# Attention pipeline: q/k duplication moved from ScalarE copies to SP-queue DMAs, and the row maxima stored as one DMA-loaded row in place of eight masked rows

A Trainium2 kernel in raw Bass, reviewed for correctness before it was run.

## The reference

~~~python
import numpy as np
import jax
import jax.numpy as jnp
def _softmax(x, axis=-1):
    return jax.nn.softmax(x, axis=axis)
def _gelu(x):
    return jax.nn.gelu(x, approximate=True)
def _silu(x):
    return jax.nn.silu(x)
def _sigmoid(x):
    return jax.nn.sigmoid(x)
def _layernorm(x, axis=-1, eps=1e-05):
    m = jnp.mean(x, axis=axis, keepdims=True)
    v = jnp.var(x, axis=axis, keepdims=True)
    return (x - m) / jnp.sqrt(v + eps)
def _scatter_add(tgt, idx, src, axis=0):
    return tgt.at[idx].add(src)
def _segment_sum(src, seg, n):
    return jax.ops.segment_sum(src, seg, n)
kernel_name = 'mk_lm_tower_d1_tok_ids512_r4_483175'
def setup_inputs(seed: int=0):
    np.random.seed(seed)
    _w = jnp.asarray
    def _rec_inputs():
        import jax
        import jax.numpy as jnp
        _rk = jax.random.key(seed)
        x = jax.random.randint(jax.random.fold_in(_rk, 1), (2, 1024), 0, 125, jnp.int32)
        return x
    x = _rec_inputs()
    def _L0_tok_setup():
        import jax, jax.numpy as jnp
        import numpy as np
        VOCAB = 125
        DIM = 128
        CONTEXT = 2
        GROUPS = DIM // 4
        key = jax.random.key(seed)
        k1, k2, k3 = jax.random.split(key, 3)
        y = jax.random.randint(k1, (64, 512), 0, VOCAB, dtype=jnp.int64)
        emb_table = jax.random.normal(k2, (VOCAB, DIM), dtype=jnp.float32)
        conv_w = jax.random.normal(k3, (DIM, DIM // GROUPS, CONTEXT), dtype=jnp.float32) * 0.1
        return {'y': y, 'emb_table': emb_table, 'conv_w': conv_w}
    _L0_tok_all = _L0_tok_setup()
    _L0_tok_in = {k: v for k, v in _L0_tok_all.items() if k in ('emb_table', 'conv_w')}
    del _L0_tok_all
    def _L0_attn_setup():
        import jax, jax.numpy as jnp
        import numpy as np
        DIM = 128
        HEADS = 8
        DIM_HEAD = 64
        INNER = HEADS * DIM_HEAD
        key = jax.random.key(seed)
        kx, kq, kk, kv, ko = jax.random.split(key, 5)
        x = jax.random.normal(kx, (2, 1024, DIM), dtype=jnp.float32)
        lim = float(np.sqrt(6.0 / (DIM + INNER)))
        Wq = jax.random.uniform(kq, (INNER, DIM), minval=-lim, maxval=lim, dtype=jnp.float32)
        Wk = jax.random.uniform(kk, (INNER, DIM), minval=-lim, maxval=lim, dtype=jnp.float32)
        Wv = jax.random.uniform(kv, (INNER, DIM), minval=-lim, maxval=lim, dtype=jnp.float32) * 0.67
        lim_o = float(np.sqrt(6.0 / (INNER + DIM)))
        Wo = jax.random.uniform(ko, (DIM, INNER), minval=-lim_o, maxval=lim_o, dtype=jnp.float32) * 0.67
        return {'x': x, 'Wq': Wq, 'Wk': Wk, 'Wv': Wv, 'Wo': Wo}
    _L0_attn_all = _L0_attn_setup()
    _L0_attn_in = {k: v for k, v in _L0_attn_all.items() if k in ('Wq', 'Wk', 'Wv', 'Wo')}
    del _L0_attn_all
    def _L0_ffn_setup():
        import jax, jax.numpy as jnp
        import numpy as np
        MICRO_BATCHES = 2
        TOP_K = 2
        D = 128
        E = 8
        B, S = (8, 2048)
        key = jax.random.key(seed)
        ks = jax.random.split(key, 12)
        s = 0.02
        return {'x': jax.random.normal(ks[0], (B, S, D), dtype=jnp.float32), 'ln_g': jnp.ones((D,), jnp.float32), 'ln_b': jnp.zeros((D,), jnp.float32), 'attn_w': jax.random.normal(ks[1], (D, D), jnp.float32) * s, 'attn_b': jnp.zeros((D,), jnp.float32), 'gate_w': jax.random.normal(ks[2], (E, D), jnp.float32) * s, 'fc1_w': jax.random.normal(ks[3], (E, 4 * D, D), jnp.float32) * s, 'fc1_b': jnp.zeros((E, 4 * D), jnp.float32), 'fc2_w': jax.random.normal(ks[4], (E, D, 4 * D), jnp.float32) * s, 'fc2_b': jnp.zeros((E, D), jnp.float32), 'next_w': jax.random.normal(ks[5], (D, D), jnp.float32) * s, 'next_b': jnp.zeros((D,), jnp.float32)}
    _L0_ffn_all = _L0_ffn_setup()
    _L0_ffn_in = {k: v for k, v in _L0_ffn_all.items() if k in ('ln_g', 'ln_b', 'attn_w', 'attn_b', 'gate_w', 'fc1_w', 'fc1_b', 'fc2_w', 'fc2_b', 'next_w', 'next_b')}
    del _L0_ffn_all
    return {'x': x, 'L0_tok_emb_table': _L0_tok_in['emb_table'], 'L0_tok_conv_w': _L0_tok_in['conv_w'], 'L0_attn_Wq': _L0_attn_in['Wq'], 'L0_attn_Wk': _L0_attn_in['Wk'], 'L0_attn_Wv': _L0_attn_in['Wv'], 'L0_attn_Wo': _L0_attn_in['Wo'], 'L0_ffn_ln_g': _L0_ffn_in['ln_g'], 'L0_ffn_ln_b': _L0_ffn_in['ln_b'], 'L0_ffn_attn_w': _L0_ffn_in['attn_w'], 'L0_ffn_attn_b': _L0_ffn_in['attn_b'], 'L0_ffn_gate_w': _L0_ffn_in['gate_w'], 'L0_ffn_fc1_w': _L0_ffn_in['fc1_w'], 'L0_ffn_fc1_b': _L0_ffn_in['fc1_b'], 'L0_ffn_fc2_w': _L0_ffn_in['fc2_w'], 'L0_ffn_fc2_b': _L0_ffn_in['fc2_b'], 'L0_ffn_next_w': _L0_ffn_in['next_w'], 'L0_ffn_next_b': _L0_ffn_in['next_b']}
def reference(x, L0_tok_emb_table, L0_tok_conv_w, L0_attn_Wq, L0_attn_Wk, L0_attn_Wv, L0_attn_Wo, L0_ffn_ln_g, L0_ffn_ln_b, L0_ffn_attn_w, L0_ffn_attn_b, L0_ffn_gate_w, L0_ffn_fc1_w, L0_ffn_fc1_b, L0_ffn_fc2_w, L0_ffn_fc2_b, L0_ffn_next_w, L0_ffn_next_b):
    import jax
    import jax.numpy as jnp
    def _L0_tok_ref(y, emb_table, conv_w):
        import jax, jax.numpy as jnp
        import numpy as np
        VOCAB = 125
        DIM = 128
        CONTEXT = 2
        GROUPS = DIM // 4
        mask = y >= 0
        emb = emb_table[jnp.clip(y, 0)] * mask[..., None].astype(emb_table.dtype)
        x = jnp.transpose(emb, (0, 2, 1))
        x = jnp.pad(x, ((0, 0), (0, 0), (CONTEXT - 1, 0)))
        out = jax.lax.conv_general_dilated(x, conv_w, window_strides=(1,), padding='VALID', dimension_numbers=('NCH', 'OIH', 'NCH'), feature_group_count=GROUPS)
        out = jnp.transpose(out, (0, 2, 1))
        return jax.nn.relu(out)
    def _L0_attn_ref(x, Wq, Wk, Wv, Wo):
        import jax, jax.numpy as jnp
        import numpy as np
        DIM = 128
        HEADS = 8
        DIM_HEAD = 64
        INNER = HEADS * DIM_HEAD
        scale = DIM_HEAD ** (-0.5)
        b, n, _ = x.shape
        def proj(W):
            t = jnp.einsum('bnc,ec->bne', x, W)
            return t.reshape(b, n, HEADS, DIM_HEAD).transpose(0, 2, 1, 3)
        q, k, v = (proj(Wq), proj(Wk), proj(Wv))
        dots = jnp.einsum('bhqd,bhkd->bhqk', q, k) * scale
        attn = jax.nn.softmax(dots, axis=-1)
        out = jnp.einsum('bhqk,bhkd->bhqd', attn, v)
        out = out.transpose(0, 2, 1, 3).reshape(b, n, INNER)
        out = jnp.einsum('bne,ce->bnc', out, Wo)
        return out + x
    def _L0_ffn_ref(x, ln_g, ln_b, attn_w, attn_b, gate_w, fc1_w, fc1_b, fc2_w, fc2_b, next_w, next_b):
        import jax, jax.numpy as jnp
        import numpy as np
        MICRO_BATCHES = 2
        TOP_K = 2
        D = 128
        E = 8
        B, S = (8, 2048)
        b, s, d = x.shape
        xf = x.reshape(b * s, d)
        mu = jnp.mean(xf, axis=-1, keepdims=True)
        var = jnp.var(xf, axis=-1, keepdims=True)
        normed = (xf - mu) / jnp.sqrt(var + 1e-05) * ln_g + ln_b
        x_attn = normed @ attn_w.T + attn_b + xf
        logits = x_attn @ gate_w.T
        _scores, _indices = jax.lax.top_k(logits, TOP_K)
        e = fc1_w.shape[0]
        t = b * s // (MICRO_BATCHES * e)
        tok = x_attn.reshape(MICRO_BATCHES, e, t, d)
        h = jnp.einsum('meti,ehi->meth', tok, fc1_w) + fc1_b[None, :, None, :]
        h = jax.nn.gelu(h, approximate=False)
        y = jnp.einsum('meth,edh->metd', h, fc2_w) + fc2_b[None, :, None, :]
        yf = y.reshape(b * s, d)
        out = jax.nn.gelu(yf @ next_w.T + next_b, approximate=False)
        return out.reshape(b, s, d)
    h = _L0_tok_ref(x, L0_tok_emb_table, L0_tok_conv_w)
    h = h + _L0_attn_ref(_layernorm(h, axis=-1), L0_attn_Wq, L0_attn_Wk, L0_attn_Wv, L0_attn_Wo)
    h = h + _L0_ffn_ref(_layernorm(h, axis=-1), L0_ffn_ln_g, L0_ffn_ln_b, L0_ffn_attn_w, L0_ffn_attn_b, L0_ffn_gate_w, L0_ffn_fc1_w, L0_ffn_fc1_b, L0_ffn_fc2_w, L0_ffn_fc2_b, L0_ffn_next_w, L0_ffn_next_b)
    return h
_drawn_inputs = setup_inputs
def setup_inputs(seed=0):
    import zlib
    import numpy as np
    out = dict(_drawn_inputs(seed))
    spreads = {'L0_ffn_ln_g': (1.0, 0.6),
     'L0_ffn_ln_b': (0.0, 0.8),
     'L0_ffn_attn_b': (0.0, 0.8),
     'L0_ffn_fc1_b': (0.0, 0.8),
     'L0_ffn_fc2_b': (0.0, 0.8),
     'L0_ffn_next_b': (0.0, 0.8)}
    factors = {'L0_attn_Wq': 3.886,
     'L0_attn_Wk': 3.827,
     'L0_ffn_attn_w': 8.0,
     'L0_ffn_fc1_w': 8.0,
     'L0_ffn_fc2_w': 8.0,
     'L0_ffn_next_w': 5.117}
    for name, (base, spread) in spreads.items():
        noise = np.random.default_rng([zlib.crc32(name.encode()), seed]).standard_normal(out[name].shape)
        drawn = base * np.exp(spread * noise) if base else spread * noise
        out[name] = jnp.asarray(drawn.astype(out[name].dtype))
    for name, factor in factors.items():
        out[name] = (out[name] * factor).astype(out[name].dtype)
    return out
~~~

## The kernel before

This version passed the check below.

Parts that the change does not touch are left out, as marked.

~~~python
from contextlib import ExitStack
import concourse.bass as bass
from concourse import mybir
F32 = mybir.dt.float32
F32R = mybir.dt.float32r
BF16 = mybir.dt.bfloat16
I32 = mybir.dt.int32
ALU = mybir.AluOpType
ACT = mybir.ActivationFunctionType
AX = mybir.AxisListType
C = 128
B, S = 2, 1024
HEADS, D = 8, 64
PAIRS = HEADS // 2
STEPS = B * PAIRS
CHUNK = 128
NCH = B * S // CHUNK
KCH = S // CHUNK
GROUP = 4
NG = NCH // GROUP
E, HID = 8, 512
HC = HID // 128
TAPS = 2
EPS = 1e-5
SCALE = float(D) ** -0.5
BANK = 512
SLOTS = 3
POOL_ADDS = 4
MAXES = [("max", h, qc) for h in range(2) for qc in range(KCH)]
MAXES_IN = (0, 2, 3, 3, 2, 2, 2, 2)
assert sum(MAXES_IN) == len(MAXES)
PROLOGUE = ([(("q",), -2), (("k",), -2)] + [(item, -1) for item in MAXES]
            + [(("rows",), -1), (("q",), -1), (("k",), -1)])
def step_order(prepare):
    order = []
    for kc in range(KCH):
# ... lines 37 to 44 left out
ITEMS = len([i for i in step_order(True) if i[0] != "pv"])
assert ITEMS % SLOTS == 0
def numbered(prepare=True):
    n = 0
    for item in step_order(prepare):
# ... lines 50 to 56 left out
def slot_of(n):
    return (len(PROLOGUE) + n) % SLOTS
def target(item, s):
    return s + {"q": 2, "k": 2, "max": 1, "rows": 1}.get(item[0], 0)
def parity(item, p):
    return 1 - p if item[0] in ("max", "rows") else p
def adds_before_reuse(kc):
    return kc - 1 if kc < 2 else max(kc - 2, 1)
def build(nc, x, emb, conv_w, wq, wk, wv, wo, ln_g, ln_b, attn_w, attn_b,
          fc1_w, fc1_b, fc2_w, fc2_b, next_w, next_b, out):
    VOCAB = emb.shape[0]
    with ExitStack() as ctx:
        def sem(name):
            return ctx.enter_context(nc.semaphore(name))
        def sb(name, shape, dt=F32, scope=ctx):
            return scope.enter_context(nc.sbuf_tensor(name, shape, dt))
        slots = [ctx.enter_context(nc.psum_tensor(f"slot{i}", [128, 2 * BANK], F32)) for i in range(SLOTS)]
        acc_o = ctx.enter_context(nc.psum_tensor("acc_o", [128, 2 * BANK], F32))
        def bank(k):
            t = slots[k // 2] if k < 2 * SLOTS else acc_o
            return t[:, (k % 2) * BANK:(k % 2 + 1) * BANK]
        ident = sb("ident", [128, 128])
        ones32 = sb("ones32", [128, 32])
        iota_i = sb("iota_i", [128, 1], I32)
        iota_f = sb("iota_f", [128, 1])
        eps = sb("eps", [128, 1])
        group_mask = sb("group_mask", [128, 32])
        chunk_mask = sb("chunk_mask", [KCH, KCH, CHUNK], BF16)
        woT = sb("woT", [128, PAIRS, C])
        small = sb("small", [128, 2 * C + 43])
        next_b_row = sb("next_b_row", [128, C])
        stats = sb("stats", [128, GROUP, 6])
        mv = sb("mv", [128, GROUP, 2])
        std = sb("std", [128, GROUP])
        rstd = sb("rstd", [128, GROUP])
        residual = sb("residual", [128, NCH, C])
        attn_out = sb("attn_out", [128, STEPS, S])
        v_all = sb("v_all", [128, STEPS, KCH, 2 * D])
        with ExitStack() as front:
# ... lines 96 to 104 left out
            raw_bias = sb("raw_bias", [43, C], F32, front)
        with ExitStack() as att:
            sums = [sb(f"sums{h}", [128, S], F32, att) for h in range(2)]
            den_sb = sb("den_sb", [128, BANK], F32, att)
            den_flat = sb("den_flat", [128, 2 * S // 128], F32, att)
            inv_flat = sb("inv_flat", [128, 2 * S // 128], F32, att)
            inv_sb = sb("inv_sb", [128, S], F32, att)
            o_sb = sb("o_sb", [128, S], F32, att)
            wqk = sb("wqk", [C, PAIRS, 2, 2 * D], F32, att)
            xR = sb("xR", [C, B * S], F32R, att)
            xL = sb("xL", [C, B * S], F32R, att)
            w_stR = sb("w_stR", [C, 2, 2 * D], F32R, att)
            w_stL = sb("w_stL", [C, 2, 2 * D], F32R, att)
            q_full = [[sb(f"q_full{p}{h}", [128, S], F32R, att) for h in range(2)] for p in range(2)]
            q_max = [[sb(f"q_max{p}{h}", [128, S], F32R, att) for h in range(2)] for p in range(2)]
            k_round = [[sb(f"k_round{p}{h}", [128, S], F32R, att) for h in range(2)] for p in range(2)]
            k_rest = [[sb(f"k_rest{p}{h}", [128, S], F32R, att) for h in range(2)] for p in range(2)]
            v_st = [sb(f"v_st{p}", [128, KCH, 2 * D], F32, att) for p in range(2)]
            probs = [[sb(f"probs{h}{i}", [128, S], F32, att) for i in range(2)] for h in range(2)]
            maxes = [sb(f"maxes{h}", [128, KCH], F32, att) for h in range(2)]
        fc1T = sb("fc1T", [128, E, HC, C])
        fc2T = sb("fc2T", [128, E, HC, C])
        normed2 = sb("normed2", [128, NCH, C])
        h1n = sb("h1n", [128, NCH, C])
        normT = [sb(f"normT{i}", [128, BANK]) for i in range(2)]
        xaT = sb("xaT", [C, B * S])
        hidT = [sb(f"hidT{i}", [128, HC, B * CHUNK]) for i in range(2)]
        yT = [sb(f"yT{i}", [C, B * CHUNK]) for i in range(2)]
        z_pre = [sb(f"z_pre{i}", [128, B, C]) for i in range(2)]
        z_act = [sb(f"z_act{i}", [128, B, C]) for i in range(2)]
# ... lines 135 to 138 left out
        PAD = 2 * NCH * C
# ... lines 140 to 144 left out
        FCN = E * HC * C
# ... lines 146 to 153 left out
        out_stored = [sem("out_stored_even"), sem("out_stored_odd")]
        zeroed, consts_made = sem("zeroed"), sem("consts_made")
        iota_cast, onehot_made, diag_made = sem("iota_cast"), sem("onehot_made"), sem("diag_made")
        turned, tables_sb, folded_ready, folded_sb = sem("turned"), sem("tables_sb"), sem("folded_ready"), sem("folded_sb")
        weights_sb, wv_rest, small_sb = sem("weights_sb"), sem("wv_rest"), sem("small_sb")
        conv_filled, h0_made, residual_made = sem("conv_filled"), sem("h0_made"), sem("residual_made")
        xt_filled, x_rounded, x_rest = sem("xt_filled"), sem("x_rounded"), sem("x_rest")
        v_filled, v_even_sb, v_odd_sb = sem("v_filled"), sem("v_even_sb"), sem("v_odd_sb")
        ln_stats, ln_aggr, ln_std, ln_rstd, ln_out = (sem(n) for n in ("ln_stats", "ln_aggr", "ln_std", "ln_rstd", "ln_out"))
        pads_made = sem("pads_made")
        filled = sem("filled")
        pv_done = sem("pv_done")
        exped = sem("exped")
        rounded = sem("rounded")
        doubled = sem("doubled")
        split = sem("split")
        maxed = sem("maxed")
        rows_made = sem("rows_made")
        summed = [sem("summed_a"), sem("summed_b")]
        den_copied = sem("den_copied")
        o_copied = sem("o_copied")
        den_spread = sem("den_spread")
        inverted = sem("inverted")
        inv_stored = sem("inv_stored")
        inv_loaded = sem("inv_loaded")
        normalised = sem("normalised")
        w_staged = sem("w_staged")
        v_staged = sem("v_staged")
# ... lines 182 to 186 left out
        def release(item, s):
            kind, v = item[0], target(item, s)
            if kind == "exp":
                return exped, s * 2 * KCH + (2 * item[1] + item[2] + 1)
            if kind in "qk":
                return split, v * 4 + (2 if kind == "q" else 4)
            if kind == "max":
                return maxed, v * 2 * KCH + (KCH * item[1] + item[2] + 1)
            if kind == "rows":
                return rows_made, v * 2 + 2
            return den_copied, s + 1
        inv_dram = nc.dram_tensor("inv_scratch", [128, 2 * S // 128], F32, kind="Internal").ap()
        out_d = out.rearrange("b (e p) c -> e p b c", p=CHUNK)
        block = ctx.enter_context(nc.Block())
        @block.sync
        def _(sp):
            for b in range(B):
                sp.dma_start(ids[:, b * S:(b + 1) * S], x[b:b + 1, :].partition_broadcast(VOCAB)
                             .rearrange("p a n -> p (a n)")).then_inc(ids_loaded, 16)
            sp.dma_start(raw_w[:, 2], wv.rearrange("(r p) c -> p r c", p=128)).then_inc(w_loaded, 16)
            sp.dma_start(raw_wo, wo.rearrange("c (r e) -> c r e", e=128)).then_inc(w_loaded, 16)
            sp.dma_start(raw_small[:, 0, :], attn_w).then_inc(small_loaded, 16)
            sp.dma_start(raw_small[:, 1, :], next_w).then_inc(small_loaded, 16)
            sp.dma_start(raw_bias[0:32, :], fc1_b.rearrange("e (r p) -> (e r) p", p=128)).then_inc(small_loaded, 16)
            sp.dma_start(raw_bias[32:40, :], fc2_b).then_inc(small_loaded, 16)
            for i, vec in enumerate((ln_g, ln_b, attn_b)):
                sp.dma_start(raw_bias[40 + i:41 + i, :], vec.rearrange("(a c) -> a c", a=1)).then_inc(small_loaded, 16)
            sp.dma_start(next_b_row[:, :], next_b.rearrange("(a c) -> a c", a=1).partition_broadcast(128)
                         .rearrange("p a c -> p (a c)")).then_inc(small_loaded, 16)
            def spread(s):
                sp.wait_ge(den_copied, s + 1)
                sp.dma_start(den_flat[:, :], den_sb[0:128:32, :]).then_inc(den_spread, 16)
                sp.wait_ge(inverted, s + 1)
                sp.dma_start(inv_dram[:, :], inv_flat[:, :]).then_inc(inv_stored, 16)
                sp.wait_ge(inv_stored, s * 16 + 16)
                for h in range(2):
                    sp.dma_start(inv_sb[h * D:(h + 1) * D, :],
                                 inv_dram[h * 64:(h + 1) * 64, :].rearrange("(a p) n -> a (p n)", a=1)
                                 .partition_broadcast(D).rearrange("p a n -> p (a n)")).then_inc(inv_loaded, 16)
            spread(0)
            with sp.Fori(1, STEPS - 2, 2) as it:
                spread(it)
                spread(it + 1)
            sp.wait_ge(v_staged, STEPS)
            for e in range(0, E, 2):
                sp.dma_start(raw_fc1[:, e:e + 2], fc1_w[e:e + 2].rearrange("e (r p) c -> p e r c", p=128)).then_inc(fc_loaded, 16)
                sp.dma_start(raw_fc2[:, e:e + 2], fc2_w[e:e + 2].rearrange("e d (r c) -> d e r c", c=C)).then_inc(fc_loaded, 16)
            spread(STEPS - 1)
            for e in range(E):
                sp.wait_ge(out_made, e + 1)
                sp.dma_start(out_d[e], out_sb[e % 2][:, :, :]).then_inc(out_stored[e % 2], 16)
            for stored in out_stored:
                sp.wait_ge(stored, 16 * E // 2)
        @block.tensor
        def _(pe):
# ... lines 242 to 256 left out
            pe.wait_ge(tables_sb, 2)
            pe.matmul(bank(7)[0:VOCAB, 0:TAPS * C], embT[:, :], convT[:, :], start=True, stop=True).then_inc(folded_ready, 1)
            pe.wait_ge(small_loaded, 16 * 8)
            for i in range(2):
# ... lines 261 to 277 left out
            for g in range(NG):
# ... lines 279 to 291 left out
                for j in range(GROUP):
                    t = g * GROUP + j
                    if t >= 4:
                        pe.wait_ge((v_even_sb, v_odd_sb)[t % 2], (t - 4) // 2 + 1)
                    rows = slice(t * CHUNK, (t + 1) * CHUNK)
                    for i, (xs, ws) in enumerate(((xR, wvR), (xL, wvR), (xR, wvL))):
                        last = pe.matmul(bank(4 + t % 4), xs[:, rows], ws[:, :], start=(i == 0), stop=(i == 2))
                    last.then_inc(v_filled, 1)
            def prep_item(item, slot, p, v, token0):
                kind = item[0]
                if kind in "qk":
                    if kind == "q":
                        pe.wait_ge(w_staged, v * 2 + 2)
                    w = "qk".index(kind)
                    for half in range(2):
                        cols = bass.ds(token0 + half * BANK, BANK)
                        for i, (ws, xs) in enumerate(((w_stR, xR), (w_stL, xR), (w_stR, xL))):
                            last = pe.matmul(slot[:, half * BANK:(half + 1) * BANK], ws[:, w, :], xs[:, cols],
                                             start=(i == 0), stop=(i == 2))
                elif kind == "max":
                    _, h, qc = item
                    if h == 0 and qc == 0:
                        pe.wait_ge(doubled, v * 4 + 2)
                        pe.wait_ge(split, v * 4 + 4)
                    for half in range(2):
                        cols = slice(half * BANK, (half + 1) * BANK)
                        last = pe.matmul(slot[:, cols], q_full[p][h][:, qc * CHUNK:(qc + 1) * CHUNK],
                                         k_round[p][h][:, cols], start=True, stop=True)
                else:
                    pe.wait_ge(maxed, v * 2 * KCH + 2 * KCH)
                    for h in range(2):
                        last = pe.transpose(slot[0:KCH, h * BANK:h * BANK + CHUNK], maxes[h][:, :], ident[:, :])
                last.then_inc(filled, 1)
            def pe_step(s, p, prepare, s_is_first=False):
                token0 = (((s + 2) // PAIRS) % B) * S if prepare else 0
                if s_is_first:
                    earlier = PROLOGUE
                else:
                    earlier = [(i, s - 1) for i, n in numbered(True) if n is not None]
                emptied = [release(i, es) for i, es in earlier[-SLOTS:]]
                for item, n in numbered(prepare):
                    if n is None:
                        kc = item[1]
                        pe.wait_ge(exped, s * 2 * KCH + (2 * kc + 2))
                        if kc == 0:
                            pe.wait_ge(v_staged, s + 1)
                            if not s_is_first:
                                pe.wait_ge(o_copied, s)
                        for half in range(2):
                            cols = slice(half * BANK, (half + 1) * BANK)
                            for h in range(2):
                                last = pe.matmul(acc_o[h * D:(h + 1) * D, cols], v_st[p][:, kc, h * D:(h + 1) * D],
                                                 probs[h][kc % 2][:, cols], start=(kc == 0), stop=(kc == KCH - 1))
                        last.then_inc(pv_done, 1)
                        continue
                    slot = slots[slot_of(n)]
                    pe.wait_ge(*emptied[n])
                    emptied.append(release(item, s))
                    if item[0] == "exp":
                        _, kc, h = item
                        if kc == 0:
                            pe.wait_ge(doubled, s * 4 + 4)
                            pe.wait_ge(rows_made, s * 2 + (h + 1))
                        keys = slice(kc * CHUNK, (kc + 1) * CHUNK)
                        for i, (ks, qs) in enumerate(((k_round, q_full), (k_rest, q_max))):
                            for half in range(2):
                                cols = slice(half * BANK, (half + 1) * BANK)
                                last = pe.matmul(slot[:, cols], ks[p][h][:, keys], qs[p][h][:, cols],
                                                 start=(i == 0), stop=(i == 1))
                        last.then_inc(filled, 1)
                    elif item[0] == "den":
                        for h in range(2):
                            pe.wait_ge(summed[h], (s + 1) * (KCH - 1))
                        for h in range(2):
                            for half in range(2):
                                quad = 32 * (2 * h + half)
                                last = pe.matmul(slot[quad:quad + 32, 0:BANK], ones32[:, :],
                                                 sums[h][:, half * BANK:(half + 1) * BANK], start=True, stop=True)
                        last.then_inc(filled, 1)
                    else:
                        prep_item(item, slot, parity(item, p), target(item, s), token0)
            pe.wait_ge(v_even_sb, NCH // 2)
            pe.wait_ge(v_odd_sb, NCH // 2)
            pe.wait_ge(pads_made, 1)
            emptied = []
            for n, (item, s) in enumerate(PROLOGUE):
                if n >= SLOTS:
                    pe.wait_ge(*emptied[n - SLOTS])
                emptied.append(release(item, s))
                prep_item(item, slots[n % SLOTS], target(item, s) % 2, target(item, s), 0)
# ... lines 382 to 426 left out
            def hidden(e):
# ... lines 428 to 431 left out
                if e >= SLOTS:
                    pe.wait_ge(hid_made, HC * (e - SLOTS + 1))
                toks = xaT[:, :].rearrange("c (b n) -> c b n", b=B)[:, :, e * CHUNK:(e + 1) * CHUNK]
                slot = slots[e % SLOTS][:, :].rearrange("p (r b n) -> p r b n", r=HC, b=B)
# ... lines 436 to 461 left out
        def _(act):
# ... lines 463 to 466 left out
            for w in range(2):
                act.wait_ge(turned, 2 + w)
                src = bank(1 + w).rearrange("c (r n) -> c r n", n=128)
                act.copy(wqk[:, :, w, :], src).then_inc(weights_sb, 1)
            act.wait_ge(turned, 4)
            act.copy(wvR[:, :], bank(3)).then_inc(weights_sb, 2)
            act.wait_ge(turned, 5)
            act.copy(woT[:, :, :], bank(4).rearrange("p (r c) -> p r c", c=C)).then_inc(weights_sb, 2)
            def ln_sqrt(n):
                act.wait_ge(ln_aggr, GROUP * (n + 1))
# ... lines 477 to 484 left out
            for g in range(NG):
                ln_sqrt(g)
                act.wait_ge(xt_filled, g + 1)
                act.copy(xR[:, g * BANK:(g + 1) * BANK], bank(2 + g % 2)).then_inc(x_rounded, 1)
                if g + 2 < NG:
                    relu(g + 2)
                for j in range(0, GROUP, 2):
                    b, kc = divmod(g * GROUP + j, KCH)
                    act.wait_ge(v_filled, g * GROUP + j + 1)
                    act.copy(v_all[:, b * PAIRS:(b + 1) * PAIRS, kc, :],
                             bank(4 + j).rearrange("p (r d) -> p r d", r=PAIRS)).then_inc(v_even_sb, 1)
            def act_item(item, count, slot, p, s, first):
                kind = item[0]
                if kind == "exp":
                    _, kc, h = item
                    act.wait_ge(filled, count)
                    if not (first and kc < 2):
                        act.wait_ge(pv_done, s * KCH + (kc - 1))
                        act.wait_ge(summed[h], s * (KCH - 1) + adds_before_reuse(kc))
                    act.activation(probs[h][kc % 2][:, :], slot[:, :], ACT.Exp, scale=SCALE).then_inc(exped, 1)
                elif kind in "qk":
                    act.wait_ge(filled, count)
                    for h in range(2):
                        act.copy((q_full if kind == "q" else k_round)[p][h][0:D, :],
                                 slot[h * D:(h + 1) * D, :]).then_inc(rounded, 1)
                elif kind == "den":
                    act.wait_ge(pv_done, s * KCH + KCH)
                    if not first:
                        act.wait_ge(normalised, s)
                    act.copy(o_sb[:, :], acc_o[:, :]).then_inc(o_copied, 1)
                    act.wait_ge(filled, count)
                    act.copy(den_sb[:, :], slot[:, 0:BANK]).then_inc(den_copied, 1)
            def second_copies(kind, p, v):
                act.wait_ge(rounded, v * 4 + (2 if kind == "q" else 4))
                for h in range(2):
                    if kind == "q":
                        act.copy(q_max[p][h][0:D, :], q_full[p][h][0:D, :].bitcast(F32)).then_inc(doubled, 1)
                    else:
                        act.copy(k_round[p][h][D:128, :], k_round[p][h][0:D, :].bitcast(F32)).then_inc(doubled, 1)
            def act_step(s, p, prepare, first=False):
                for item, n in numbered(prepare):
                    if prepare and item == ("exp", 1, 0):
                        second_copies("k", 1 - p, s + 1)
                    if prepare and item == ("pv", 3):
                        second_copies("q", 1 - p, s + 1)
                    if n is not None:
                        act_item(item, item_count(s, n), slots[slot_of(n)], parity(item, p), s, first)
            act.wait_ge(pads_made, 1)
            for n, (item, s) in enumerate(PROLOGUE):
                act_item(item, n + 1, slots[n % SLOTS], target(item, s) % 2, s, True)
                if n == 1:
                    second_copies("k", 0, 0)
                    second_copies("q", 0, 0)
            act_step(0, 0, True, first=True)
            with act.Fori(1, STEPS - 2, 2) as it:
                act_step(it, 1, True)
                act_step(it + 1, 0, True)
            act_step(STEPS - 1, 1, False)
            def fct_copy(k):
                act.wait_ge(fct_filled, k + 1)
                if k == 0:
                    act.wait_ge(normalised, STEPS)
                act.copy(fc1T[:, k // 2, :, :], bank(k % 4).rearrange("p (r c) -> p r c", c=C)).then_inc(fct_even_sb, 1)
            def norm_t(g):
                act.wait_ge(nt_filled, g + 1)
# ... lines 550 to 552 left out
            def xa_copy(g):
                act.wait_ge(xa_filled, g + 1)
                act.activation(xaT[:, g * BANK:(g + 1) * BANK], bank(4 + g), ACT.Identity, bias=attn_b_col).then_inc(xa_made, 1)
            act.wait_ge(o_copied, STEPS)
            for what, i in (("ln", 0), ("fct", 0), ("fct", 2), ("ln", 1), ("fct", 4), ("fct", 6), ("nt", 0),
# ... lines 558 to 583 left out
        def _(dve):
# ... lines 585 to 588 left out
            for t in range(TAPS):
                dve.tensor_tensor(conv_diag[:, t, :].rearrange("o (g i) -> o g i", i=4),
                                  conv_sb[:, :, t].unsqueeze(1).broadcast_to([C, 32, 4]),
                                  group_mask[:, :].unsqueeze(2).broadcast_to([C, 32, 4]), ALU.mult).then_inc(diag_made, 1)
            dve.wait_ge(iota_cast, 1)
            dve.wait_ge(ids_loaded, 16 * B)
# ... lines 595 to 606 left out
            def layernorm(n, src, dst):
# ... lines 608 to 617 left out
                for j in range(GROUP):
                    dve.tensor_scalar(dst[:, j, :], src[:, j, :], mv[:, j, 0:1], rstd[:, j:j + 1],
                                      ALU.subtract, ALU.mult).then_inc(ln_out, 1)
            for g in range(NG):
                own = slice(g * GROUP, (g + 1) * GROUP)
                dve.wait_ge(h0_made, g + 1)
                layernorm(g, h0[:, own, :], x1[:, own, :])
                dve.wait_ge(x_rounded, g + 1)
                dve.tensor_tensor(xL[:, g * BANK:(g + 1) * BANK], bank(2 + g % 2),
                                  xR[:, g * BANK:(g + 1) * BANK].bitcast(F32), ALU.subtract).then_inc(x_rest, 1)
                for j in range(1, GROUP, 2):
                    b, kc = divmod(g * GROUP + j, KCH)
                    dve.wait_ge(v_filled, g * GROUP + j + 1)
                    dve.tensor_copy(v_all[:, b * PAIRS:(b + 1) * PAIRS, kc, :],
                                    bank(4 + j).rearrange("p (r d) -> p r d", r=PAIRS)).then_inc(v_odd_sb, 1)
            def stage_w(v):
                src = wqk[:, v % PAIRS, :, :]
                dve.tensor_copy(w_stR[:, :, :], src).then_inc(w_staged, 1)
                dve.wait_ge(w_staged, v * 2 + 1)
                dve.tensor_tensor(w_stL[:, :, :], src, w_stR[:, :, :].bitcast(F32), ALU.subtract).then_inc(w_staged, 1)
            def dve_item(item, count, slot, p, s):
                kind = item[0]
                if kind == "exp":
                    _, kc, h = item
                    if h == 1 and kc >= POOL_ADDS:
                        dve.wait_ge(exped, s * 2 * KCH + (2 * kc + 1))
                        dve.wait_ge(summed[0], s * (KCH - 1) + (kc - 1))
                        dve.tensor_tensor(sums[0][:, :], sums[0][:, :], probs[0][kc % 2][:, :], ALU.add).then_inc(summed[0], 1)
                elif kind in "qk":
                    whole = q_full if kind == "q" else k_round
                    for h in range(2):
                        rest = q_full[p][h][D:128, :] if kind == "q" else k_rest[p][h][0:D, :]
                        dve.wait_ge(rounded, target(item, s) * 4 + (h + (1 if kind == "q" else 3)))
                        dve.tensor_tensor(rest, slot[h * D:(h + 1) * D, :], whole[p][h][0:D, :].bitcast(F32),
                                          ALU.subtract).then_inc(split, 1)
                elif kind == "max":
                    _, h, qc = item
                    dve.wait_ge(filled, count)
                    dve.reduce_max(maxes[h][:, qc:qc + 1], slot[:, :], AX.X).then_inc(maxed, 1)
                elif kind == "rows":
                    dve.wait_ge(filled, count)
                    for h in range(2):
                        dve.tensor_tensor(q_max[p][h][D:D + KCH, :].rearrange("c (a n) -> c a n", a=KCH),
                                          slot[0:KCH, h * BANK:h * BANK + CHUNK].unsqueeze(1)
                                          .broadcast_to([KCH, KCH, CHUNK]),
                                          chunk_mask[:, :, :], ALU.mult).then_inc(rows_made, 1)
            def invert(s):
                dve.wait_ge(den_spread, s * 16 + 16)
                dve.reciprocal(inv_flat[:, :], den_flat[:, :]).then_inc(inverted, 1)
            def stage_v(v, p):
                dve.tensor_copy(v_st[p][:, :, :], v_all[:, v, :, :]).then_inc(v_staged, 1)
            def dve_step(s, p, prepare, first=False):
                for item, n in numbered(prepare):
                    if item == ("pv", 0):
                        if not first:
                            invert(s - 1)
                        if prepare:
                            if not first:
                                dve.wait_ge(pv_done, s * KCH)
                            stage_v(s + 1, 1 - p)
                    if n is not None:
                        dve_item(item, item_count(s, n), slots[slot_of(n)], parity(item, p), s)
                    if item == ("max", 0, 2):
                        stage_w(s + 2)
            dve.wait_ge(pads_made, 1)
            dve.wait_ge(v_even_sb, NCH // 2)
            dve.wait_ge(v_odd_sb, NCH // 2)
            stage_v(0, 0)
            stage_w(0)
            for n, (item, s) in enumerate(PROLOGUE):
                dve_item(item, n + 1, slots[n % SLOTS], target(item, s) % 2, s)
                if item == ("max", 0, 2):
                    stage_w(1)
            dve_step(0, 0, True, first=True)
            with dve.Fori(1, STEPS - 2, 2) as it:
                dve_step(it, 1, True)
                dve_step(it + 1, 0, True)
            dve_step(STEPS - 1, 1, False)
            invert(STEPS - 1)
            def fct_copy(k):
# ... lines 698 to 712 left out
            for e in range(E + 1):
                if e < E:
                    dve.wait_ge(y_filled, e + 1)
                    dve.tensor_scalar(yT[e % 2][:, :], acc_o[:, (e % 2) * BANK:(e % 2) * BANK + B * CHUNK],
                                      fc2_b_col[:, e:e + 1], None, ALU.add).then_inc(y_made, 1)
                if e >= 1:
                    i = (e - 1) % 2
                    dve.wait_ge(z_filled, e)
                    if e >= 3:
                        dve.wait_ge(z_made, e - 2)
                    dve.tensor_tensor(z_pre[i][:, :, :],
                                      acc_o[:, i * BANK + B * CHUNK:(i + 1) * BANK].rearrange("p (b c) -> p b c", b=B),
                                      next_b_row[:, :].unsqueeze(1).broadcast_to([128, B, C]), ALU.add).then_inc(z_biased, 1)
        @block.gpsimd
        def _(pool):
            pool.memset(ident[:, :], 0.0).then_inc(zeroed, 1)
            pool.memset(chunk_mask[:, :, :], 0.0).then_inc(zeroed, 1)
            pool.memset(group_mask[:, :], 1.0).then_inc(zeroed, 1)
            pool.memset(ones32[:, :], 1.0)
            pool.memset(eps[:, :], EPS)
            pool.iota(iota_i[:, :], pattern=[[0, 1]], base=0, channel_multiplier=1)
            pool.wait_ge(zeroed, 3)
            pool.affine_select(out=group_mask[:, :], in_=group_mask[:, :], compare_op=ALU.is_ge, fill=0.0, base=0,
                               pattern=[[-4, 32]], channel_multiplier=1).then_inc(zeroed, 1)
            pool.wait_ge(zeroed, 4)
            pool.affine_select(out=group_mask[:, :], in_=group_mask[:, :], compare_op=ALU.is_ge, fill=0.0, base=3,
                               pattern=[[4, 32]], channel_multiplier=-1)
            pool.affine_select(out=ident[:, :], in_=ident[:, :], compare_op=ALU.not_equal, fill=1.0, base=0,
                               pattern=[[-1, 128]], channel_multiplier=1).then_inc(consts_made, 1)
            pool.affine_select(out=chunk_mask[:, :, :], in_=chunk_mask[:, :, :], compare_op=ALU.not_equal, fill=-1.0, base=0,
                               pattern=[[-1, KCH], [0, CHUNK]], channel_multiplier=1)
            for p in range(2):
                for h in range(2):
                    pool.memset(q_max[p][h][:, :].bitcast(F32), 0.0)
                    last = pool.memset(k_rest[p][h][:, :].bitcast(F32), 1.0)
            last.then_inc(pads_made, 1)
            for g in range(NG):
                own = slice(g * GROUP, (g + 1) * GROUP)
                pool.wait_ge(ln_out, GROUP * (g + 1))
                pool.wait_ge(onehot_made, B + 1)
                pool.tensor_tensor(residual[:, own, :], h0[:, own, :], x1[:, own, :], ALU.add).then_inc(residual_made, 1)
            def normalise(s):
                pool.wait_ge(inv_loaded, s * 32 + 32)
                pool.tensor_tensor(attn_out[:, s, :], o_sb[:, :], inv_sb[:, :], ALU.mult).then_inc(normalised, 1)
            def pool_step(s, p, prepare, first=False):
                for kc in range(1, KCH):
                    if kc == 6 and not first:
                        normalise(s - 1)
                    for h in range(2):
                        if h == 0 and kc >= POOL_ADDS:
                            continue
                        pool.wait_ge(exped, s * 2 * KCH + (2 * kc + h + 1))
                        if kc == 1 and not first:
                            pool.wait_ge(den_copied, s)
                        if kc > 1:
                            pool.wait_ge(summed[h], s * (KCH - 1) + (kc - 1))
                        before = probs[h][0] if kc == 1 else sums[h]
                        pool.tensor_tensor(sums[h][:, :], before[:, :], probs[h][kc % 2][:, :], ALU.add).then_inc(summed[h], 1)
            pool_step(0, 0, True, first=True)
            with pool.Fori(1, STEPS - 2, 2) as it:
# ... lines 773 to 777 left out
            for e in range(E):
                pool.wait_ge(z_made, e + 1)
                if e >= 2:
                    pool.wait_ge(out_stored[e % 2], 16 * (e // 2))
                pool.tensor_tensor(out_sb[e % 2][:, :, :], z_act[e % 2][:, :, :], h1[:, :, e, :], ALU.add).then_inc(out_made, 1)
_INS = ["x", "L0_tok_emb_table", "L0_tok_conv_w", "L0_attn_Wq", "L0_attn_Wk", "L0_attn_Wv", "L0_attn_Wo",
        "L0_ffn_ln_g", "L0_ffn_ln_b", "L0_ffn_attn_w", "L0_ffn_attn_b", "L0_ffn_fc1_w", "L0_ffn_fc1_b",
        "L0_ffn_fc2_w", "L0_ffn_fc2_b", "L0_ffn_next_w", "L0_ffn_next_b"]
_OUT = ((2, 1024, 128), "float32")
def kernel(**inputs):
# ... lines 788 to 792 left out
    for name in _INS:
        a = np.ascontiguousarray(inputs[name])
        arrays[f"in_{name}"] = a
        args.append(nc.dram_tensor(f"in_{name}", a.shape, mybir.dt.from_np(a.dtype), kind="ExternalInput").ap())
    args.append(nc.dram_tensor("out_h", _OUT[0], mybir.dt.from_np(np.dtype(_OUT[1])), kind="ExternalOutput").ap())
# ... lines 798 to 801 left out
~~~

## The change

The change takes the second copies of the rounded q and k off ScalarE. SP now issues SBUF-to-SBUF DMAs that fill the upper half of `k_round` and the lower half of `q_max` as soon as ScalarE has rounded both. The eight chunk-masked maximum rows become one row: VectorE negates the transposed maxima into `neg_max`, and a DMA per head flattens them into row `D` of `q_max`, so `chunk_mask` disappears. VectorE also exchanges its handling of `q` and `rows`, and `doubled` is split into `k_doubled` and `q_doubled` so that the max matmuls wait only for k.

~~~diff
--- before.py
+++ after.py
@@ -2,9 +2,8 @@
 import concourse.bass as bass
 from concourse import mybir
 F32 = mybir.dt.float32
 F32R = mybir.dt.float32r
-BF16 = mybir.dt.bfloat16
 I32 = mybir.dt.int32
 ALU = mybir.AluOpType
 ACT = mybir.ActivationFunctionType
 AX = mybir.AxisListType
@@ -80,9 +79,8 @@
         iota_i = sb("iota_i", [128, 1], I32)
         iota_f = sb("iota_f", [128, 1])
         eps = sb("eps", [128, 1])
         group_mask = sb("group_mask", [128, 32])
-        chunk_mask = sb("chunk_mask", [KCH, KCH, CHUNK], BF16)
         woT = sb("woT", [128, PAIRS, C])
         small = sb("small", [128, 2 * C + 43])
         next_b_row = sb("next_b_row", [128, C])
         stats = sb("stats", [128, GROUP, 6])
@@ -121,8 +119,9 @@
             k_rest = [[sb(f"k_rest{p}{h}", [128, S], F32R, att) for h in range(2)] for p in range(2)]
             v_st = [sb(f"v_st{p}", [128, KCH, 2 * D], F32, att) for p in range(2)]
             probs = [[sb(f"probs{h}{i}", [128, S], F32, att) for i in range(2)] for h in range(2)]
             maxes = [sb(f"maxes{h}", [128, KCH], F32, att) for h in range(2)]
+            neg_max = sb("neg_max", [KCH, 2, CHUNK], F32R, att)
         fc1T = sb("fc1T", [128, E, HC, C])
         fc2T = sb("fc2T", [128, E, HC, C])
         normed2 = sb("normed2", [128, NCH, C])
         h1n = sb("h1n", [128, NCH, C])
@@ -164,12 +163,14 @@
         filled = sem("filled")
         pv_done = sem("pv_done")
         exped = sem("exped")
         rounded = sem("rounded")
-        doubled = sem("doubled")
+        k_doubled = sem("k_doubled")
+        q_doubled = sem("q_doubled")
         split = sem("split")
         maxed = sem("maxed")
         rows_made = sem("rows_made")
+        rows_loaded = sem("rows_loaded")
         summed = [sem("summed_a"), sem("summed_b")]
         den_copied = sem("den_copied")
         o_copied = sem("o_copied")
         den_spread = sem("den_spread")
@@ -192,9 +193,9 @@
                 return split, v * 4 + (2 if kind == "q" else 4)
             if kind == "max":
                 return maxed, v * 2 * KCH + (KCH * item[1] + item[2] + 1)
             if kind == "rows":
-                return rows_made, v * 2 + 2
+                return rows_made, v + 1
             return den_copied, s + 1
         inv_dram = nc.dram_tensor("inv_scratch", [128, 2 * S // 128], F32, kind="Internal").ap()
         out_d = out.rearrange("b (e p) c -> e p b c", p=CHUNK)
         block = ctx.enter_context(nc.Block())
@@ -222,12 +223,31 @@
                 for h in range(2):
                     sp.dma_start(inv_sb[h * D:(h + 1) * D, :],
                                  inv_dram[h * 64:(h + 1) * 64, :].rearrange("(a p) n -> a (p n)", a=1)
                                  .partition_broadcast(D).rearrange("p a n -> p (a n)")).then_inc(inv_loaded, 16)
-            spread(0)
+            def double(p, v):
+                sp.wait_ge(rounded, v * 4 + 4)
+                for h in range(2):
+                    sp.dma_start(k_round[p][h][D:128, :].bitcast(F32), k_round[p][h][0:D, :].bitcast(F32)).then_inc(k_doubled, 16)
+                for h in range(2):
+                    sp.dma_start(q_max[p][h][0:D, :].bitcast(F32), q_full[p][h][0:D, :].bitcast(F32)).then_inc(q_doubled, 16)
+            def max_rows(p, v):
+                sp.wait_ge(rows_made, v + 1)
+                for h in range(2):
+                    sp.dma_start(q_max[p][h][D:D + 1, :].bitcast(F32).rearrange("a (c n) -> a c n", c=KCH),
+                                 neg_max[:, h, :].bitcast(F32)).then_inc(rows_loaded, 16)
+            def sp_step(s, p):
+                max_rows(1 - p, s + 1)
+                double(p, s + 2)
+                spread(s)
+            sp.wait_ge(pads_made, 1)
+            double(0, 0)
+            max_rows(0, 0)
+            double(1, 1)
+            sp_step(0, 0)
             with sp.Fori(1, STEPS - 2, 2) as it:
-                spread(it)
-                spread(it + 1)
+                sp_step(it, 1)
+                sp_step(it + 1, 0)
             sp.wait_ge(v_staged, STEPS)
             for e in range(0, E, 2):
                 sp.dma_start(raw_fc1[:, e:e + 2], fc1_w[e:e + 2].rearrange("e (r p) c -> p e r c", p=128)).then_inc(fc_loaded, 16)
                 sp.dma_start(raw_fc2[:, e:e + 2], fc2_w[e:e + 2].rearrange("e d (r c) -> d e r c", c=C)).then_inc(fc_loaded, 16)
@@ -310,9 +330,9 @@
                                              start=(i == 0), stop=(i == 2))
                 elif kind == "max":
                     _, h, qc = item
                     if h == 0 and qc == 0:
-                        pe.wait_ge(doubled, v * 4 + 2)
+                        pe.wait_ge(k_doubled, v * 32 + 32)
                         pe.wait_ge(split, v * 4 + 4)
                     for half in range(2):
                         cols = slice(half * BANK, (half + 1) * BANK)
                         last = pe.matmul(slot[:, cols], q_full[p][h][:, qc * CHUNK:(qc + 1) * CHUNK],
@@ -349,10 +369,10 @@
                     emptied.append(release(item, s))
                     if item[0] == "exp":
                         _, kc, h = item
                         if kc == 0:
-                            pe.wait_ge(doubled, s * 4 + 4)
-                            pe.wait_ge(rows_made, s * 2 + (h + 1))
+                            pe.wait_ge(q_doubled, s * 32 + 32)
+                            pe.wait_ge(rows_loaded, s * 32 + 32)
                         keys = slice(kc * CHUNK, (kc + 1) * CHUNK)
                         for i, (ks, qs) in enumerate(((k_round, q_full), (k_rest, q_max))):
                             for half in range(2):
                                 cols = slice(half * BANK, (half + 1) * BANK)
@@ -513,29 +533,15 @@
                         act.wait_ge(normalised, s)
                     act.copy(o_sb[:, :], acc_o[:, :]).then_inc(o_copied, 1)
                     act.wait_ge(filled, count)
                     act.copy(den_sb[:, :], slot[:, 0:BANK]).then_inc(den_copied, 1)
-            def second_copies(kind, p, v):
-                act.wait_ge(rounded, v * 4 + (2 if kind == "q" else 4))
-                for h in range(2):
-                    if kind == "q":
-                        act.copy(q_max[p][h][0:D, :], q_full[p][h][0:D, :].bitcast(F32)).then_inc(doubled, 1)
-                    else:
-                        act.copy(k_round[p][h][D:128, :], k_round[p][h][0:D, :].bitcast(F32)).then_inc(doubled, 1)
             def act_step(s, p, prepare, first=False):
                 for item, n in numbered(prepare):
-                    if prepare and item == ("exp", 1, 0):
-                        second_copies("k", 1 - p, s + 1)
-                    if prepare and item == ("pv", 3):
-                        second_copies("q", 1 - p, s + 1)
                     if n is not None:
                         act_item(item, item_count(s, n), slots[slot_of(n)], parity(item, p), s, first)
             act.wait_ge(pads_made, 1)
             for n, (item, s) in enumerate(PROLOGUE):
                 act_item(item, n + 1, slots[n % SLOTS], target(item, s) % 2, s, True)
-                if n == 1:
-                    second_copies("k", 0, 0)
-                    second_copies("q", 0, 0)
             act_step(0, 0, True, first=True)
             with act.Fori(1, STEPS - 2, 2) as it:
                 act_step(it, 1, True)
                 act_step(it + 1, 0, True)
@@ -634,9 +640,9 @@
                 src = wqk[:, v % PAIRS, :, :]
                 dve.tensor_copy(w_stR[:, :, :], src).then_inc(w_staged, 1)
                 dve.wait_ge(w_staged, v * 2 + 1)
                 dve.tensor_tensor(w_stL[:, :, :], src, w_stR[:, :, :].bitcast(F32), ALU.subtract).then_inc(w_staged, 1)
-            def dve_item(item, count, slot, p, s):
+            def dve_item(item, count, slot, p, s, first=False):
                 kind = item[0]
                 if kind == "exp":
                     _, kc, h = item
                     if h == 1 and kc >= POOL_ADDS:
@@ -655,20 +661,23 @@
                     dve.wait_ge(filled, count)
                     dve.reduce_max(maxes[h][:, qc:qc + 1], slot[:, :], AX.X).then_inc(maxed, 1)
                 elif kind == "rows":
                     dve.wait_ge(filled, count)
-                    for h in range(2):
-                        dve.tensor_tensor(q_max[p][h][D:D + KCH, :].rearrange("c (a n) -> c a n", a=KCH),
-                                          slot[0:KCH, h * BANK:h * BANK + CHUNK].unsqueeze(1)
-                                          .broadcast_to([KCH, KCH, CHUNK]),
-                                          chunk_mask[:, :, :], ALU.mult).then_inc(rows_made, 1)
+                    if not first:
+                        dve.wait_ge(rows_loaded, target(item, s) * 32)
+                    dve.tensor_scalar(neg_max[:, :, :], slot[0:KCH, :].rearrange("c (h n) -> c h n", h=2)[:, :, 0:CHUNK],
+                                      -1.0, None, ALU.mult).then_inc(rows_made, 1)
             def invert(s):
                 dve.wait_ge(den_spread, s * 16 + 16)
                 dve.reciprocal(inv_flat[:, :], den_flat[:, :]).then_inc(inverted, 1)
             def stage_v(v, p):
                 dve.tensor_copy(v_st[p][:, :, :], v_all[:, v, :, :]).then_inc(v_staged, 1)
             def dve_step(s, p, prepare, first=False):
-                for item, n in numbered(prepare):
+                items = list(numbered(prepare))
+                if prepare:
+                    q, rows = (next(i for i, (item, _) in enumerate(items) if item == (kind,)) for kind in ("q", "rows"))
+                    items[q], items[rows] = items[rows], items[q]
+                for item, n in items:
                     if item == ("pv", 0):
                         if not first:
                             invert(s - 1)
                         if prepare:
@@ -684,9 +693,9 @@
             dve.wait_ge(v_odd_sb, NCH // 2)
             stage_v(0, 0)
             stage_w(0)
             for n, (item, s) in enumerate(PROLOGUE):
-                dve_item(item, n + 1, slots[n % SLOTS], target(item, s) % 2, s)
+                dve_item(item, n + 1, slots[n % SLOTS], target(item, s) % 2, s, True)
                 if item == ("max", 0, 2):
                     stage_w(1)
             dve_step(0, 0, True, first=True)
             with dve.Fori(1, STEPS - 2, 2) as it:
@@ -725,23 +734,20 @@
                                       next_b_row[:, :].unsqueeze(1).broadcast_to([128, B, C]), ALU.add).then_inc(z_biased, 1)
         @block.gpsimd
         def _(pool):
             pool.memset(ident[:, :], 0.0).then_inc(zeroed, 1)
-            pool.memset(chunk_mask[:, :, :], 0.0).then_inc(zeroed, 1)
             pool.memset(group_mask[:, :], 1.0).then_inc(zeroed, 1)
             pool.memset(ones32[:, :], 1.0)
             pool.memset(eps[:, :], EPS)
             pool.iota(iota_i[:, :], pattern=[[0, 1]], base=0, channel_multiplier=1)
-            pool.wait_ge(zeroed, 3)
+            pool.wait_ge(zeroed, 2)
             pool.affine_select(out=group_mask[:, :], in_=group_mask[:, :], compare_op=ALU.is_ge, fill=0.0, base=0,
                                pattern=[[-4, 32]], channel_multiplier=1).then_inc(zeroed, 1)
-            pool.wait_ge(zeroed, 4)
+            pool.wait_ge(zeroed, 3)
             pool.affine_select(out=group_mask[:, :], in_=group_mask[:, :], compare_op=ALU.is_ge, fill=0.0, base=3,
                                pattern=[[4, 32]], channel_multiplier=-1)
             pool.affine_select(out=ident[:, :], in_=ident[:, :], compare_op=ALU.not_equal, fill=1.0, base=0,
                                pattern=[[-1, 128]], channel_multiplier=1).then_inc(consts_made, 1)
-            pool.affine_select(out=chunk_mask[:, :, :], in_=chunk_mask[:, :, :], compare_op=ALU.not_equal, fill=-1.0, base=0,
-                               pattern=[[-1, KCH], [0, CHUNK]], channel_multiplier=1)
             for p in range(2):
                 for h in range(2):
                     pool.memset(q_max[p][h][:, :].bitcast(F32), 0.0)
                     last = pool.memset(k_rest[p][h][:, :].bitcast(F32), 1.0)
~~~

## The check

The check is the build for the chip, then a run in the instruction-level simulator with its race detector on. The run must end, and the outputs must be finite and agree with the reference within bounds. The ways it can end:

A. it passes
B. a data race: two accesses to the same memory (SBUF, PSUM or DRAM) that nothing orders, a PSUM bank conflict among them
C. a semaphore race: a wait that different increments can meet, or an increment or clear that is not ordered with a wait and can change what the wait sees
D. deadlock or hang: instructions wait on each other for ever, whether the build finds the cycle, the simulator stops, or the run times out
E. NaN or inf turns up in an output or on the way
F. wrong values: finite, but they differ from the reference by more than the check allows
G. a read of memory that was never written or still holds another tile's data, or an access out of bounds
H. the build refuses the kernel: no space, an operand or instruction that the hardware rules do not allow, or a check of the builder such as low-precision accumulation
I. the chip stops the program with an error

## The review, before the run

**`q_doubled` (least trusted).** Each `double(p, v)` adds 2 × 16 to `q_doubled`. The only reader is PE at the first exps of step v: `pe.wait_ge(q_doubled, s * 32 + 32)`.

`double` for v+1 is issued at the end of step v-1, after `sp.wait_ge(rounded, v * 4 + 4)` with its own v. The chain behind that wait is ScalarE, then `filled`, then PE's q/k matmuls of step v-1. By then PE has waited for `q_doubled` only up to v*32. So at v=0 the q DMAs of v and v+1 may be in flight together on one semaphore.

With v=0: the wait for 32 can be met by 16 from one head of v=0 plus 16 from v=1, while the other head of `q_max[0]` is still landing. `max_rows(0, 0)` does not help, because `rows_made` descends from `k_doubled`, not from `q_doubled`. Sharing the SP queue does not help either: the Trainium skill's "DMA: Bandwidth & Descriptors" says completion is not FIFO per issuing engine and asks for one semaphore per in-flight slot. The kernel's older `out_stored` pair, even and odd, obeys that rule; `q_doubled` does not.

**`k_doubled`.** Safe. The max matmuls of target v wait for v*32+32 before PE fills q/k of v+1, so the counts never mix.

**`rows_loaded`.** Safe. DVE waits `rows_loaded >= target * 32` before rewriting `neg_max`, so loads of v finish before those of v+1 start. Step 7 needs 256, and v=0..7 give 256.

**`rows_made`.** It rises once per target, and `release` was changed to v+1. SP waits v+1 before reading `neg_max`.

**The last `double`.** `sp_step(6, 0)` issues `double(0, 8)`. Step 6 does produce q/k for target 8, and `rounded` reaches 36, so it does not hang. Nobody waits for 288 on either semaphore.

Once `att` closes, its bytes are handed to `h1n`, `xaT`, `hidT` and `z_act`. By offsets, `xaT` covers 53248–61440 and `q_max[0][0]` starts at 57472. Only later DMAs on the same queue separate the stray transfers from these writes, so this is a second possible report, a data race, much later in the run.

**Reuse of `q_max`, `k_round`, `q_full`.** Overwriting parity p waits for `rounded`. That follows PE's q/k items, which come after the exps of step s in PE order. The DMA sources are rewritten two targets later, after PE has waited both doubled counts. The Pool memsets of `q_max` are covered by `sp.wait_ge(pads_made, 1)`.

**SP order and hangs.** `sp_step` issues `max_rows` and `double` before `spread`, so the k copies that step s+1 needs go out before SP blocks on `inverted`. No cycle found.

**DVE swap.** If `q` and `rows` are neighbours in the omitted `step_order`, three slots suffice: neither slot must be freed before the other is filled. If `k` stood between them, `split` would count k before q and free the wrong slot. The order is not shown, so a small doubt stays.

**`zeroed`.** Two memsets and one select now give 3, matching `wait_ge(zeroed, 2)` and `(zeroed, 3)`.

**Space.** 2048 bytes per partition go and 1024 come, so the total falls. `neg_max` sits at the end of `att`, beyond the later FFN tensors shown.

**Shapes and dtypes.** `neg_max[:, h, :]` is 8×128 into a 1×8×128 view, 1024 elements in the same order. `den_flat` already uses unequal shapes. Both sides are bitcast to F32, so no cast DMA arises. A builder rule on float32r operands written by DMA is possible, but F32 memsets already write `q_max`.

**Numerics.** Row 64 meets a row of ones in `k_rest`, and rows 65–127 stay zero. The maximum is rounded to float32r as before, and numerator and denominator share it.

Chances: A 26%, B 20%, C 40%, D 5%, E 1%, F 2%, G 1%, H 4%, I 1%.

Forecast: C

## The result

The version failed with a semaphore race.

~~~text
SemaphoreRace: SP (I-76) increments semaphore 139:q_doubled from 32 to 48 and is not ordered after PE (I-429)'s wait for it >= 32, which can be met by SP (I-68) (incremented it to 16), SP (I-69) (incremented it to 32) and also by SP (I-69) (incremented it to 32) and this update: on hardware the wait may pass after either.
~~~

## The repair

A later version passed the same check. Against the failing version:

~~~diff
--- before.py
+++ after.py
@@ -159,19 +159,19 @@
         xt_filled, x_rounded, x_rest = sem("xt_filled"), sem("x_rounded"), sem("x_rest")
         v_filled, v_even_sb, v_odd_sb = sem("v_filled"), sem("v_even_sb"), sem("v_odd_sb")
         ln_stats, ln_aggr, ln_std, ln_rstd, ln_out = (sem(n) for n in ("ln_stats", "ln_aggr", "ln_std", "ln_rstd", "ln_out"))
         pads_made = sem("pads_made")
         filled = sem("filled")
         pv_done = sem("pv_done")
         exped = sem("exped")
         rounded = sem("rounded")
         k_doubled = sem("k_doubled")
-        q_doubled = sem("q_doubled")
+        q_doubled = [sem("q_doubled_even"), sem("q_doubled_odd")]
         split = sem("split")
         maxed = sem("maxed")
         rows_made = sem("rows_made")
         rows_loaded = sem("rows_loaded")
         summed = [sem("summed_a"), sem("summed_b")]
         den_copied = sem("den_copied")
         o_copied = sem("o_copied")
         den_spread = sem("den_spread")
         inverted = sem("inverted")
@@ -223,19 +223,19 @@
                 for h in range(2):
                     sp.dma_start(inv_sb[h * D:(h + 1) * D, :],
                                  inv_dram[h * 64:(h + 1) * 64, :].rearrange("(a p) n -> a (p n)", a=1)
                                  .partition_broadcast(D).rearrange("p a n -> p (a n)")).then_inc(inv_loaded, 16)
             def double(p, v):
                 sp.wait_ge(rounded, v * 4 + 4)
                 for h in range(2):
                     sp.dma_start(k_round[p][h][D:128, :].bitcast(F32), k_round[p][h][0:D, :].bitcast(F32)).then_inc(k_doubled, 16)
                 for h in range(2):
-                    sp.dma_start(q_max[p][h][0:D, :].bitcast(F32), q_full[p][h][0:D, :].bitcast(F32)).then_inc(q_doubled, 16)
+                    sp.dma_start(q_max[p][h][0:D, :].bitcast(F32), q_full[p][h][0:D, :].bitcast(F32)).then_inc(q_doubled[p], 16)
             def max_rows(p, v):
                 sp.wait_ge(rows_made, v + 1)
                 for h in range(2):
                     sp.dma_start(q_max[p][h][D:D + 1, :].bitcast(F32).rearrange("a (c n) -> a c n", c=KCH),
                                  neg_max[:, h, :].bitcast(F32)).then_inc(rows_loaded, 16)
             def sp_step(s, p):
                 max_rows(1 - p, s + 1)
                 double(p, s + 2)
                 spread(s)
@@ -364,19 +364,19 @@
                                                  probs[h][kc % 2][:, cols], start=(kc == 0), stop=(kc == KCH - 1))
                         last.then_inc(pv_done, 1)
                         continue
                     slot = slots[slot_of(n)]
                     pe.wait_ge(*emptied[n])
                     emptied.append(release(item, s))
                     if item[0] == "exp":
                         _, kc, h = item
                         if kc == 0:
-                            pe.wait_ge(q_doubled, s * 32 + 32)
+                            pe.wait_ge(q_doubled[p], (s - p) * 16 + 32)
                             pe.wait_ge(rows_loaded, s * 32 + 32)
                         keys = slice(kc * CHUNK, (kc + 1) * CHUNK)
                         for i, (ks, qs) in enumerate(((k_round, q_full), (k_rest, q_max))):
                             for half in range(2):
                                 cols = slice(half * BANK, (half + 1) * BANK)
                                 last = pe.matmul(slot[:, cols], ks[p][h][:, keys], qs[p][h][:, cols],
                                                  start=(i == 0), stop=(i == 1))
                         last.then_inc(filled, 1)
                     elif item[0] == "den":
~~~

## Why

**The fault.** Every q DMA, of either parity, counts on one semaphore: `sp.dma_start(q_max[p][h][0:D, :].bitcast(F32), q_full[p][h][0:D, :].bitcast(F32)).then_inc(q_doubled, 16)`. PE reads that count at the first exps of each step: `pe.wait_ge(q_doubled, s * 32 + 32)`. Nothing makes PE pass this wait for step s before SP issues the q DMAs of target s+1.

**The instructions in the message.** A PE threshold of 32 means s = 0, so I-429 is one of the two waits in step 0, one per head. On SP, I-68 and I-69 take the count to 16 and 32, so they are the two q DMAs of `double(0, 0)`. If each wait counts as one instruction, the code after I-69 runs as follows:
- I-70 is the `rows_made` wait, and I-71 and I-72 are the two row DMAs of `max_rows(0, 0)`.
- I-73 is the `rounded` wait of `double(1, 1)`, and I-74 and I-75 are its k DMAs.
- I-76 is its first q DMA, the update from 32 to 48.

**Why I-76 can come before the wait.** `double(1, 1)` waits for `rounded` >= 8. ScalarE reaches 8 once PE has filled the last two items of `PROLOGUE`, `(("q",), -1), (("k",), -1)`. PE runs all of `PROLOGUE` before the exps of step 0, so it owes no wait on `q_doubled` by then. The gate through `max_rows(0, 0)` does not help: `rows_made` follows from the max matmuls, which wait for `k_doubled`.

Up to four increments of 16, two per target, can therefore be outstanding against a wait for 32. I-69 and I-76 together can meet it while I-68's head of `q_max[0]` has not landed. The message names exactly that pair. The same overlap holds between s = 1 and s = 2.

**Why the earlier version had no such race.** `doubled` was incremented by ScalarE copies on one in-order engine, so a count named a fixed prefix of the copies. Separate DMAs give no such prefix.

**Why `k_doubled` escapes.** PE waits for v * 32 + 32 at the first max matmul of target v. In `PROLOGUE` it fills the q and k of target 1 only after the maxes of target 0. The next k increments are therefore ordered after the wait. In a step, PE's q item waits for `w_staged`, which VectorE raises for that target only after reducing `("max", 0, 2)`, so the same order holds there.

**The repair.** `q_doubled` becomes a pair, `double` counts on `q_doubled[p]`, and PE waits for `pe.wait_ge(q_doubled[p], (s - p) * 16 + 32)`. The thresholds are 32, 64, 96 and 128 for s = 0, 2, 4, 6 on the even one, and the same for s = 1, 3, 5, 7 on the odd one.

The next increments on semaphore p belong to target s+2. They wait for ScalarE's rounding of q and k that PE fills in step s. Those items overwrite `q_full[p]` and `k_round[p]`, which the exps of step s read, so they follow those exps and the wait in PE order. The repair thus adds a real separation: no increment of target s+2 can count towards the wait of step s. It cures the fault and does not merely silence the check. All three changed places are needed.

**Not settled.** `step_order` is not printed in full, so the place of q and k within a step is inferred from that overwriting. The trailing `double(0, 8)` remains in the version that passed. The check did not object to it, but no chip run shows what it does.

## On a chip

Yes, it could do harm: the page "DMA: Bandwidth & Descriptors" of the Trainium skill states that two in-flight DMAs sharing a semaphore can satisfy a wait before the earlier one has landed. PE would then multiply `k_rest` with old or zeroed contents of `q_max`, giving finite scores whose `k_rest` correction is wrong; whether the outputs would then leave the check's bounds is not known. In step 0 the q DMAs of target 0 are issued well before the wait, so the harm would depend on timing; not run on a chip.

## The review in hindsight

The review named both the cause and the letter. The deciding step was to ask how far PE had waited when SP issues the next q DMAs: "By then PE has waited for `q_doubled` only up to v*32". It then found the mix the tool reports, "16 from one head of v=0 plus 16 from v=1". Comparing with `k_doubled`, whose wait comes before the next fill, separated the bad counter from the good one, and the repair left `k_doubled` and `rows_loaded` alone.

One weakness is the 20% on a data race from the stray `double(0, 8)`. The version that passed still issues it, so this check did not report it. The chain on `q_doubled` was complete for v=0 and needed no left-out line beyond the calls of `pe_step`, so it deserved more than 40%.

## What to carry to other kernels

When a copy moves from a compute engine to a DMA, recheck every wait on its counter: increments of separate DMAs in flight together need not arrive in issue order, so a count no longer names a prefix. For each wait on such a counter, find the next increment on that semaphore and prove that it can only be issued after the wait has passed, or only after the increments that the wait counts have landed. If the producer may run one target ahead, give each buffer parity its own semaphore and recompute the thresholds, as the repair does, then make the same check on each of them: a producer that could run two targets ahead would bring the race back. Two counters fed by the same routine can differ, because their waits stand at different places in the consumer's order.
